# A change to a kernel

A Trainium2 kernel in raw Bass. Each change is traced through the code before it is run; then its result is given, and at the end why.

## The inputs

From the reference program:

~~~python
kernel_name = 'mk_seq_preln_d2_jaxref_r8_4417a1'
~~~

The reference program's inputs, by name, type and shape:

~~~text
L0_attn_x: float32 [2, 1024, 128]
L0_attn_ln1_g: float32 [2, 128]
L0_attn_ln1_b: float32 [2, 128]
L0_attn_ln2_g: float32 [2, 128]
L0_attn_ln2_b: float32 [2, 128]
L0_attn_wq: float32 [2, 128, 128]
L0_attn_bq: float32 [2, 128]
L0_attn_wk: float32 [2, 128, 128]
L0_attn_bk: float32 [2, 128]
L0_attn_wv: float32 [2, 128, 128]
L0_attn_bv: float32 [2, 128]
L0_attn_wo: float32 [2, 128, 128]
L0_attn_w1: float32 [2, 128, 512]
L0_attn_b1: float32 [2, 512]
L0_attn_w2: float32 [2, 512, 128]
L0_ffn_wqkv: float32 [2, 128, 1536]
L0_ffn_q_scale: float32 [2, 64]
L0_ffn_k_scale: float32 [2, 64]
L0_ffn_wo: float32 [2, 512, 128]
L0_ffn_ln_g: float32 [2, 128]
L0_ffn_ln_b: float32 [2, 128]
L0_ffn_w1: float32 [2, 128, 682]
L0_ffn_b1: float32 [2, 682]
L0_ffn_w2: float32 [2, 341, 128]
L0_ffn_b2: float32 [2, 128]
L1_attn_qkv_w: float32 [128, 384]
L1_attn_qkv_b: float32 [384]
L1_attn_rq_w: float32 [128, 32]
L1_attn_rq_b: float32 [32]
L1_attn_rkv_w: float32 [128, 64]
L1_attn_rkv_b: float32 [64]
L1_attn_rout_w: float32 [32, 128]
L1_attn_rout_b: float32 [128]
L1_attn_out_w: float32 [128, 128]
L1_attn_out_b: float32 [128]
L1_attn_gl_w: float32 [8, 1]
L1_attn_gr_w: float32 [8, 1]
L1_ffn_Wr: float32 [128, 64]
L1_ffn_br: float32 [64]
L1_ffn_Wup: float32 [64, 128, 32]
L1_ffn_bup: float32 [64, 32]
L1_ffn_Wgate: float32 [64, 128, 32]
L1_ffn_bgate: float32 [64, 32]
L1_ffn_Wdown: float32 [64, 32, 128]
L1_ffn_bdown: float32 [64, 128]
~~~

## The kernel

This version passes the check below. Parts that the changes do not touch are left out, as marked.

~~~python
from collections import namedtuple
from contextlib import ExitStack
import numpy as np
import concourse.bass as bass
from concourse import mybir
P = 128
T = 2048
SEQ = 1024
NB = T // SEQ
NT = T // P
TPS = SEQ // P
CH = 512
NCH = T // CH
# ... lines 14 to 20 left out
E = 64
# ... lines 22 to 31 left out
U16 = mybir.dt.uint16
# ... lines 33 to 36 left out
def build(nc, a, out):
    ctx = ExitStack()
    with ctx, nc.allow_non_contiguous_dma(reason="biases as columns, one element per partition"):
        uses = {}
        def sb(name, shape, dt=F32, stack=ctx):
            uses[name] = uses.get(name, 0) + 1
            return stack.enter_context(nc.sbuf_tensor(name if uses[name] == 1 else f"{name}_{uses[name]}", shape, dt))
        groups = {}
        def sems(phase, names, stack=ctx):
            if (phase, stack) not in groups:
                groups[phase, stack] = [stack.enter_context(nc.semaphore(f"{phase}_{n}")) for n in names.split()]
            return groups[phase, stack]
        def clear(group):
            nums = sorted(s.num for s in group)
            first = nums[0]
            for n, after in zip(nums, nums[1:] + [None]):
                if after != n + 1:
                    nc.gpsimd.sem_clear(range(first, n + 1))
                    first = after
        def chain(eng, sem, base=0):
# ... lines 57 to 62 left out
        psb = ctx.enter_context(nc.psum_tensor("psb", [P, 8, CH], F32))
        X = sb("X", [P, T])
        H = sb("H", [P, T])
        XL = sb("XL", [P, T])
# ... lines 67 to 69 left out
        warm = sb("warm", [P, 1])
        centre = sb("centre", [P, P])
        centres = [sb(f"centre{i}", [P, P]) for i in range(2)]
        eps = sb("eps", [P, 1])
        bank = [psb[:, i, :] for i in range(8)]
        def cs(c):
            return slice(c * CH, (c + 1) * CH)
        loaded, turned, kept, made = sems("start", "loaded turned kept made")
# ... lines 78 to 81 left out
                def _(sp):
                    sp.dma_start(ident[:], a["c_ident"]).then_inc(loaded, 16)
                    sp.dma_start(xtok[:], a["L0_attn_x"].rearrange("b (n p) d -> p (b n) d", p=P)).then_inc(loaded, 16)
# ... lines 85 to 101 left out
                def _(pe):
                    pe.wait_ge(loaded, 32)
                    for c in range(NCH):
                        for j in range(4):
                            last = pe.transpose(psb[:, c, j * P:(j + 1) * P], xtok[:, 4 * c + j, :], ident[:])
                        last.then_inc(turned, 1)
            clear([loaded, turned, kept, made])
        Stage = namedtuple("Stage", "flags fetch side multiply activate combine")
        def layer_norm(tag, src, dst, gain=None, bias=None, loads=None, shift=False, add=None, shifted=None, then=None):
            g = loaded, moved, centred, squared, held, var_rdy, std_rdy, inv, spread, scaled, normed = sems(
                f"norm{'even' if int(tag[1:]) % 2 == 0 else 'odd'}", "loaded moved centred squared held var_rdy std_rdy inv spread scaled normed")
            with ExitStack() as st:
# ... lines 114 to 116 left out
                with nc.Block() as block:
                    if loads is not None:
                        @block.sync
                        def _(sp):
                            sp.wait_ge(loaded, loads(sp, loaded))
                    if then is not None:
                        @block.sync
                        def _(sp):
                            then.fetch(sp)
                        if then.side is not None:
                            @block.gpsimd
                            def _(pool):
                                then.side(pool)
                    @block.tensor
                    def _(pe):
# ... lines 132 to 146 left out
                        def distribute(c):
                            pe.wait_ge(inv, c // 2 + 1)
                            if c >= 2:
                                pe.wait_ge(scaled, c - 1)
                            for j in range(4):
                                t = 4 * c + j
                                last = pe.matmul(psb[:, 6 + c % 2, j * P:(j + 1) * P], rstd[:, t:t + 1].broadcast_to([P, P]), ident[:], start=True, stop=True)
                            last.then_inc(spread, 1)
                        if add is not None:
# ... lines 156 to 160 left out
                        deviate(2)
                        average(1)
                        deviate(3)
                        average(2)
                        distribute(0)
# ... lines 166 to 172 stand in the diff
                        if shifted is not None:
                            for i in range(6):
                                pe.matmul(psb[:, 0, 0:P], centre[:], ident[:], start=True, stop=True)
                    @block.scalar
                    def _(act):
                        act.activation(warm[:], eps[:, 0:1], ACT.Sqrt)
# ... lines 179 to 181 left out
                        def root(h):
                            act.wait_ge(var_rdy, 2 * h + 2)
                            act.activation(rstd[:, 8 * h:8 * h + 8], psb[:, 4 + h, 0:8], ACT.Sqrt, bias=eps[:, 0:1]).then_inc(std_rdy, 1)
# ... lines 185 to 190 left out
                        def finish(c):
                            act.wait_ge(scaled, c + 1)
                            act.activation(dst[:, cs(c)], dst[:, cs(c)], ACT.Identity, bias=bias).then_inc(normed, 1)
# ... lines 194 to 198 left out
                        if shifted is not None:
                            for c in range(NCH):
                                act.wait_ge(scaled, c + 1)
                                shift_upper(act, dst, shifted, c)
                    if shifted is not None:
                        @block.gpsimd
                        def _(pool):
                            for c in range(NCH):
                                pool.wait_ge(scaled, c + 1)
                                shift_lower(pool, dst, shifted, c)
                    @block.vector
                    def _(dve):
# ... lines 211 to 213 left out
                        def hold(c):
# ... lines 215 to 217 left out
                            else:
                                dve.tensor_scalar(xc[:, cs(c)], bank[c], gain, None, ALU.mult).then_inc(held, 1)
                        def scale(c):
                            dve.wait_ge(spread, c + 1)
                            dve.wait_ge(held, c + 1)
                            dve.tensor_tensor(dst[:, cs(c)], xc[:, cs(c)], psb[:, 6 + c % 2, :], ALU.mult).then_inc(scaled, 1)
# ... lines 224 to 243 left out
            g = summed, added = sems("project", "summed added")
            with nc.Block() as block:
                @block.tensor
                def _(pe):
                    for c in range(NCH):
                        for j, w in enumerate(weights):
                            last = pe.matmul(bank[c], w, sources[j][:, cs(c)], start=(j == 0), stop=(j == len(weights) - 1))
                        last.then_inc(summed, 1)
                @block.vector
                def _(dve):
                    for c in range(NCH):
                        dve.wait_ge(summed, c + 1)
                        dve.tensor_tensor(dst[:, cs(c)], dst[:, cs(c)], bank[c], ALU.add).then_inc(added, 1)
# ... lines 257 to 277 left out
                    def _(sp):
                        sp.wait_ge(loaded, loads(sp, loaded))
                    @block.gpsimd
                    def _(pool):
                        for u in range(NU):
                            p = pr[:, u % NP, :]
                            pool.wait_ge(exped, u + 1)
                            pool.wait_ge(inverted, u + 1)
                            pool.tensor_tensor(p, p, rs[:, u % 2:u % 2 + 1].broadcast_to([P, SEQ]), ALU.mult).then_inc(scaled, 1)
# ... lines 287 to 386 left out
        def window_attention(tag, Q, K, V, VS, masks, prs, pt, scale, weights, dst):
# ... lines 388 to 393 left out
            with ExitStack() as st:
# ... lines 395 to 403 left out
                with nc.Block() as block:
                    @block.gpsimd
                    def _(pool):
                        for n in range(NG):
                            p = prs[n % NP]
                            pool.wait_ge(inverted, n + 1)
                            pool.wait_ge(exped, n + 1)
                            pool.tensor_tensor(p, p, rs[:, n % 2, :].unsqueeze(2).broadcast_to([P, HW, P]), ALU.mult).then_inc(scaled, 1)
                    @block.tensor
                    def _(pe):
                        def scores(n):
# ... lines 415 to 423 left out
                            for k in range(HW // 2):
                                for odd in range(2):
                                    for h in range(2):
# ... lines 427 to 429 left out
                                        last = pe.matmul(psb[64 * odd:64 * odd + 64, 2 * (n % 2) + h, k * P:(k + 1) * P], Q[r, j, q:q + 64],
                                                         K[r, j, o:o + P], start=False, stop=True, tile_position=(64 * h, 64 * odd),
                                                         skip_group_check=True)
# ... lines 433 to 455 left out
                        def project(c):
                            pe.wait_ge(exped, NG - 1 + c // 2)
                            pe.wait_ge(normed, 4 * c + 4)
                            for j, w in enumerate(weights):
                                last = pe.matmul(bank[c], w, Q[:, j, cs(c)], start=(j == 0), stop=(j == len(weights) - 1), skip_group_check=True)
                            last.then_inc(summed, 1)
# ... lines 462 to 499 left out
                        def add(c):
                            dve.wait_ge(summed, c + 1)
                            dve.tensor_tensor(dst[:, cs(c)], dst[:, cs(c)], bank[c], ALU.add).then_inc(added, 1)
# ... lines 503 to 633 left out
        def local_attention(tag, K, QM, VM, MT, masks, minus, ident2, halves, scale, result, bias, acc):
# ... lines 635 to 638 left out
            with ExitStack() as st:
# ... lines 640 to 646 left out
                with nc.Block() as block:
# ... lines 648 to 664 left out
                    def _(pe):
# ... lines 666 to 691 left out
                        def mix(k):
# ... lines 693 to 696 left out
                            for u in range(2):
                                h = 2 * half + u
                                for c in range(2):
                                    for j in range(4):
                                        r = slice(64 * c, 64 * c + 64)
                                        last = pe.matmul(vview(n, c)[32 * j:32 * j + 32, half, :], VM[r, n, h * P + 32 * j:h * P + 32 * j + 32],
                                                         pt[r, k % NP, j, u, :], start=(h == 0), stop=(h == 3), tile_position=(64 * c, 32 * j),
                                                         skip_group_check=True)
# ... lines 705 to 713 left out
                    def _(act):
                        for k in range(NG):
                            for side in range(2):
                                two = slice(2 * side, 2 * side + 2)
                                act.wait_ge(scored, 2 * k + side + 1)
                                if k >= NP:
                                    act.wait_ge(mixed, k - NP + 1)
                                act.activation(pt[:, k % NP, two, :, :], sview[:, two, :, :], ACT.Exp, scale=scale).then_inc(exped, 1)
                    @block.vector
                    def _(dve):
                        def add(n):
                            dve.wait_ge(mixed, 2 * n + 2)
                            for c in range(2):
                                w = BROAD if (n + 1) % TPS else P - 64 * c
                                x = acc[:, :, n * P + 64 * c:n * P + 64 * c + w]
                                if c:
                                    dve.wait_ge(added, 2 * n + 1)
                                dve.tensor_tensor(x, x, vview(n, c)[:, :, 0:w], ALU.add).then_inc(added, 1)
                        def norm(n):
                            own, total = (both[:, n % 2, i, :] for i in range(2))
# ... lines 734 to 752 left out
        fst = ctx.enter_context(ExitStack())
# ... lines 754 to 804 left out
        HEADS, DH = 2, 64
        with ExitStack() as st:
# ... lines 807 to 830 left out
            for l in range(LAYERS):
                with ExitStack() as sa:
# ... lines 833 to 841 left out
                    with ExitStack() as sc:
                        qf = sb("A_qf", [P, 2, CH], stack=sc)
                        kf = sb("A_kf", [P, 2, CH], stack=sc)
                        def fetch(sp):
                            sp.wait_ge(loaded, issue(sp, loaded, ffn_weights(l)))
                        def multiply(pe, ready, distribute):
# ... lines 848 to 863 left out
                        def combine(dve, scale):
# ... lines 865 to 886 left out
                        def side(pool):
# ... lines 888 to 891 left out
                        def activate(act, finish):
# ... lines 893 to 906 left out
                        layer_norm("n1", H, XL, g1[:, 0:1], b1n[:, 0:1],
                                   then=Stage(g, fetch, side, multiply, activate, combine))
# ... lines 909 to 912 left out
                g = loaded, hid_rdy, sloped, sig_rdy, hid_out, sum_rdy, added, tabled = sems("A4", "loaded hid_rdy sloped sig_rdy hid_out sum_rdy added tabled", st)
                with ExitStack() as sa:
                    sg = sb("A_sg", [P, 2, CH], stack=sa)
                    hb = sb("A_hb", [P, 2, CH], stack=sa)
                    def fetch(sp):
                        if l + 1 < LAYERS:
                            sp.wait_ge(loaded, issue(sp, loaded, attention_weights(l + 1)))
                    def side(pool):
                        rope_tables(pool, tabled)
                    def multiply(pe, ready, distribute):
# ... lines 923 to 927 left out
                        for u in range(4 * NCH):
                            c, j = divmod(u, 4)
                            if j == 0:
                                pe.wait_ge(ready, c + 1)
                            if u >= 4:
                                pe.wait_ge(hid_out, u - 3)
                            pe.matmul(bank[u % 4], w1[:, j * P:(j + 1) * P], XL[:, cs(c)], start=True, stop=True).then_inc(hid_rdy, 1)
# ... lines 935 to 939 left out
                    def activate(act, finish):
# ... lines 941 to 943 left out
                        for u in range(4 * NCH):
# ... lines 945 to 947 left out
                            act.activation(sg[:, u % 2, :], bank[u % 4], ACT.Sigmoid, bias=bhs[:, u % 4:u % 4 + 1],
                                           scale=1.702).then_inc(sig_rdy, 1)
                            if u < 3:
                                finish(1 + u)
                    def combine(dve, scale):
                        dve.tensor_scalar(bhs[:], bh[:], 1.702, None, ALU.mult).then_inc(sloped, 1)
                        def add(c):
                            dve.wait_ge(sum_rdy, 4 * c + 4)
                            dve.tensor_tensor(H[:, cs(c)], H[:, cs(c)], bank[4 + c], ALU.add).then_inc(added, 1)
                        scale(2)
                        for u in range(4 * NCH):
                            if u == 1:
                                scale(3)
# ... lines 961 to 964 left out
                                                     in1=sg[:, u % 2, :], op0=ALU.add, op1=ALU.mult).then_inc(hid_out, 1)
                            if u >= 5 and u % 4 == 1:
                                add(u // 4 - 1)
                        add(NCH - 1)
                    layer_norm("n2", H, XL, g2[:, 0:1], b2n[:, 0:1],
# ... lines 970 to 975 stand in the diff
                with ExitStack() as sa:
                    QT = sb("F_Q", [P, 4, T], stack=sa)
                    KT = sb("F_K", [P, 4, P + T], stack=sa)
                    V = sb("F_V", [P, NT, HEADS, DH], stack=sa)
                    VS = sb("F_VS", [P, NT, HEADS, DH], stack=sa)
                    g = (loaded, zeroed, staged, made, squared, v_kept, summed, rooted, inv, roped, unit, turned, q_kept, k_kept,
                         dstep, v_moved) = sems("F1", "loaded zeroed staged made squared v_kept summed rooted inv roped unit "
                                                "turned q_kept k_kept dstep v_moved", st)
                    with ExitStack() as sc, nc.Block() as block:
                        hs = XL
# ... lines 986 to 993 left out
                        def _(sp, l=l):
                            issue(sp, loaded, hidden_weights(l))
                            for n in range(NT):
                                sp.wait_ge(v_kept, n + 1)
                                if n + 1 < NT:
                                    sp.dma_start(VS[0:HALF, n + 1, :, :], V[HALF:P, n, :, :]).then_inc(v_moved, 16)
                                sp.dma_start(VS[HALF:P, n, :, :], V[0:HALF, n, :, :]).then_inc(v_moved, 16)
                            sp.wait_ge(loaded, 16 * (6 + 2 * len(FFN_BLOCKS)))
                            sp.wait_ge(v_moved, 16 * (2 * NT - 1))
                        @block.gpsimd
                        def _(pool):
# ... lines 1005 to 1007 left out
                            pool.memset(VS[0:HALF, 0, :, :], 0.0).then_inc(zeroed, 1)
                            def finish(n, o, first):
# ... lines 1010 to 1013 left out
                                pool.tensor_tensor(rs[:, o, :].rearrange("p (h d) -> p h d", d=DH), rs[:, o, :].rearrange("p (h d) -> p h d", d=DH),
                                                   rn[:, o, :].unsqueeze(2).broadcast_to([P, 2 * HEADS, DH]), ALU.mult).then_inc(unit, 1)
# ... lines 1016 to 1080 left out
                        def _(act):
                            def stage(n, o):
                                act.activation(hst[:, o, :], hs[:, ds(n * P, P)], ACT.Copy).then_inc(staged, 1)
                            def tile(n, o, first, last):
# ... lines 1085 to 1088 left out
                                act.activation(V[:, ds(n, 1), :, :].rearrange("p o h d -> p (o h d)"), bank[4], ACT.Copy).then_inc(v_kept, 1)
# ... lines 1090 to 1093 left out
                            def keep(n):
                                act.wait_ge(turned, n + 1)
                                act.activation(QT[:, :, ds(n * P, P)], bank[5].rearrange("p (j n) -> p j n", n=P), ACT.Copy).then_inc(q_kept, 1)
                                act.activation(KT[:, :, ds(P + n * P, P)], bank[6].rearrange("p (j n) -> p j n", n=P), ACT.Copy).then_inc(k_kept, 1)
                            act.activation(warm[:], eps[:, 0:1], ACT.Sqrt)
                            act.wait_ge(zeroed, 1)
# ... lines 1100 to 1113 left out
                    clear(g)
                    window_attention("F2", QT, KT, V, VS, mask, [u.rearrange("p (w n) -> p w n", n=P) for u in (XL[:, 0:2 * CH], XL[:, 2 * CH:T])]
                                     + [raw[:, o, :, :].rearrange("p s (w n) -> p (s w) n", n=P) for o in range(2)],
                                     tab[:, :, :, :].rearrange("p o s (w n) -> p o (s w) n", n=P), 8.0,
                                     [F_wo[:, j, :] for j in range(4)], H)
# ... lines 1119 to 1124 stand in the diff
                    NJ = len(FFN_BLOCKS)
                    NU = NCH * NJ
                    def fetch(sp):
                        if more:
                            issue(sp, drawn, table_parts(l + 1))
                            sp.wait_ge(loaded, issue(sp, loaded, window_weights(l + 1)))
                    def side(pool):
                        pool.wait_ge(drawn, 16 * 3)
                        rope_tables(pool, tabled)
                        pool.wait_ge(tabled, 1)
# ... lines 1135 to 1140 stand in the diff
                            m = FFN_BLOCKS[j][1]
                            pe.wait_ge(hid_out, u + 1)
                            pe.matmul(bank[4 + c], F_w2[0:m, j, :], hb[0:m, u % 2, :], start=(j == 0), stop=(j == NJ - 1)).then_inc(sum_rdy, 1)
                        for u in range(NU):
                            c, j = divmod(u, NJ)
                            o, m = FFN_BLOCKS[j]
                            if j == 0:
                                pe.wait_ge(ready, c + 1)
                            if u >= 2:
                                pe.wait_ge(hid_out, u - 1)
                            pe.matmul(psb[0:m, 2 * (u % 2), :], F_w1[:, FFN_HID + o:FFN_HID + o + m], XL[:, cs(c)], start=True, stop=True).then_inc(g_rdy, 1)
                            pe.matmul(psb[0:m, 2 * (u % 2) + 1, :], F_w1[:, o:o + m], XL[:, cs(c)], start=True, stop=True).then_inc(a_rdy, 1)
                            if u in (0, 1):
                                distribute(2 + u)
# ... lines 1155 to 1157 left out
                        if more:
                            for _ in range(10):
                                pe.matmul(psb[:, 0, 0:P], centre[:], ident[:], start=True, stop=True)
                    def activate(act, finish):
                        act.activation(warm[:], eps[:, 0:1], ACT.Gelu)
                        finish(0)
                        for u in range(NU):
# ... lines 1165 to 1169 left out
                            act.activation(gl[0:m, u % 2, :], psb[0:m, 2 * (u % 2), :], ACT.Gelu, bias=bag[0:m, 3 + j:4 + j]).then_inc(gelu_rdy, 1)
# ... lines 1171 to 1175 left out
                        if more:
                            act.wait_ge(added, NCH)
                            shift_upper(act, H, XL, NCH - 1)
                    def combine(dve, scale):
                        def add(c):
                            dve.wait_ge(sum_rdy, NJ * c + NJ)
                            dve.scalar_tensor_tensor(out=H[:, cs(c)], in0=bank[4 + c], scalar=bo[:, 0:1], in1=H[:, cs(c)],
                                                     op0=ALU.add, op1=ALU.add).then_inc(added, 1)
                            if more and c % 2 == 0:
                                dve.memset(XL[P // 2:P, c * CH:c * CH + 1], 0.0)
                        scale(2)
                        for u in range(NU):
                            j = u % NJ
                            m = FFN_BLOCKS[j][1]
                            if u == 1:
                                scale(3)
                            dve.wait_ge(gelu_rdy, u + 1)
                            dve.wait_ge(a_rdy, u + 1)
                            if u >= 2:
                                dve.wait_ge(sum_rdy, u - 1)
                            dve.scalar_tensor_tensor(out=hb[0:m, u % 2, :], in0=psb[0:m, 2 * (u % 2) + 1, :], scalar=bag[0:m, j:j + 1],
                                                     in1=gl[0:m, u % 2, :], op0=ALU.add, op1=ALU.mult).then_inc(hid_out, 1)
                            if u > NJ and u % NJ == 1:
# ... lines 1199 to 1206 stand in the diff
        with ExitStack() as st:
            wqkv = sb("G_wqkv", [P, 3 * P], stack=st)
            wrq = sb("G_wrq", [P, LD], stack=st)
            wrkv = sb("G_wrkv", [P, 2 * LD], stack=st)
            wrout = sb("G_wrout", [P, P], stack=st)
            wout = sb("G_wout", [P, P], stack=st)
            bqkv = sb("G_bqkv", [P, 3], stack=st)
            brq = sb("G_brq", [P, 1], stack=st)
            brkv = sb("G_brkv", [P, 2], stack=st)
            brout, bout, gl, gr = (sb(f"G_c{n}", [P, 1], stack=st) for n in range(4))
            rows = sb("G_rows", [P, 8], stack=st)
# ... lines 1218 to 1227 stand in the diff
                         (brout[:], a["L1_attn_rout_b"].rearrange("(p o) -> p o", o=1)),
                         (bout[:], a["L1_attn_out_b"].rearrange("(p o) -> p o", o=1))]
                for c in range(NCH):
                    r = slice(LD * c, LD * c + LD)
                    parts += [(wrout[r, :], a["L1_attn_rout_w"]), (brq[r, :], a["L1_attn_rq_b"].rearrange("(p o) -> p o", o=1)),
                              (brkv[r, :], a["L1_attn_rkv_b"].rearrange("(j p) -> p j", p=LD))]
# ... lines 1234 to 1319 stand in the diff
            g = (loaded, pooled, rq_rdy, proj, rq_out, keyed, valued, scored, maxed, split, turned, moved, rescored, exped, mixed,
                 inverted, normed, emptied) = sems(
                "G3", "loaded pooled rq_rdy proj rq_out keyed valued scored maxed split turned moved rescored exped mixed "
                "inverted normed emptied", st)
            with ExitStack() as sa, nc.Block() as block:
                lbits = sb("G_lbits", [P, P + TPS * 2 * LAT + 2 * P], BF16, stack=sa)
                own = sb("G_lown", [P, 2, LD], stack=sa)
                pool_t = sb("G_pool", [P, NB, 2, LAT], stack=sa)
                rq = sb("G_rq", [P, CH], stack=sa)
                rk = sb("G_rk", [P, NB * LAT], stack=sa)
                rkz = sb("G_rkz", [P, NB, LH, LAT], stack=sa)
                rvz = sb("G_rvz", [P, NB, 2, LD], stack=sa)
# ... lines 1332 to 1334 left out
                mt = sb("G_lmt", [P, CH], BF16, stack=sa)
                pr = sb("G_lpr", [P, 2, T], stack=sa)
                inv = sb("G_linv", [P, CH], stack=sa)
# ... lines 1338 to 1341 left out
                def _(sp):
                    sp.dma_start(lbits[:].bitcast(U16), a["c_lbits"]).then_inc(loaded, 16)
                    sp.dma_start(own[:], a["c_lown"].rearrange("p (o n) -> p o n", o=2)).then_inc(loaded, 16)
                @block.gpsimd
                def _(pool):
                    pool.memset(parts[:], 0.0).then_inc(emptied, 1)
                @block.vector
                def _(dve):
# ... lines 1350 to 1355 left out
                    dve.tensor_scalar(rk[:], psb[:, 5, 0:NB * LAT], brkv[:, 0:1], None, ALU.add).then_inc(keyed, 1)
                    dve.wait_ge(keyed, 1)
                    dve.tensor_tensor(rkz[:, :, :, :], rk[:, :].rearrange("p (b l) -> p b l", b=NB).unsqueeze(2).broadcast_to([P, NB, LH, LAT]),
                                      rows[:, 0:LH].unsqueeze(1).unsqueeze(3).broadcast_to([P, NB, LH, LAT]), ALU.mult).then_inc(keyed, 1)
                    dve.wait_ge(loaded, 32)
                    dve.wait_ge(proj, 2)
                    dve.tensor_tensor(rvz[:, :, :, :], psb[:, 6, 0:NB * LD].rearrange("p (b n) -> p b n", b=NB).unsqueeze(2).broadcast_to([P, NB, 2, LD]),
                                      own[:, :, :].unsqueeze(1).broadcast_to([P, NB, 2, LD]), ALU.mult).then_inc(valued, 1)
# ... lines 1364 to 1389 left out
                def _(pe):
# ... lines 1391 to 1441 left out
                    for o in range(2):
                        pe.wait_ge(exped, o + 1)
                        for i in range(2):
                            for c in range(NCH):
                                w = own[:, o, :] if i else rvz[:, c // 2, o, :]
                                last = pe.matmul(psb[lane(c), i, :], w, pr[:, o, cs(c)], start=(o == 0), stop=(o == 1),
                                                 tile_position=(0, LD * c), skip_group_check=True)
                    last.then_inc(mixed, 1)
                @block.scalar
                def _(act):
                    act.wait_ge(rq_rdy, 1)
                    act.activation(rq[:], bank[4], ACT.Identity, bias=brq[:, 0:1]).then_inc(rq_out, 1)
                    for o in range(2):
                        act.wait_ge(rescored, o + 1)
                        act.activation(pr[:, o, :], psb[:, 4 * o:4 * o + 4, :].rearrange("p c n -> p (c n)"), ACT.Exp, scale=DH ** -0.5).then_inc(exped, 1)
            clear(g)
            g = rem_rdy, rem, gate_rdy, gate, diff, prod, mixd, out_rdy, added = sems("G4", "rem_rdy rem gate_rdy gate diff prod mixd out_rdy added", st)
            with ExitStack() as sa, nc.Block() as block:
                R = sb("G_R", [P, T], stack=sa)
                gt = sb("G_gt", [P, T], stack=sa)
                D = sb("G_D", [P, T], stack=sa)
                @block.tensor
                def _(pe):
                    for c in range(NCH):
# ... lines 1466 to 1502 stand in the diff
            wr = sb("M_wr", [P, E], stack=st)
            br = sb("M_br", [P, E], stack=st)
            qi = sb("M_qi", [P, 2, NT], stack=st)
            tri = sb("M_tri", [P, P], stack=st)
# ... lines 1507 to 1520 left out
            def issue(sp, sem, parts):
                for d, s in parts:
                    sp.dma_start(d, s).then_inc(sem, 16)
                return 16 * len(parts)
            layer_norm("n6", X, XL, loads=lambda sp, sem: issue(
                sp, sem, [(wr[:], a["L1_ffn_Wr"]), (br[:], a["L1_ffn_br"].rearrange("(o e) -> o e", o=1).broadcast_to([P, E])),
# ... lines 1527 to 1531 left out
            g = (loaded, load0, load1, load2, up_rdy, gate_rdy, silu, gated, built, logit, soft, shifted, exped, scored, turned, lower, upper, kept,
                 compared, ended, summed, spread, less, tied, counted, rstep, folded, chosen, split, based) = sems(
# ... lines 1534 to 1563 left out
            with ExitStack() as sa, nc.Block() as block:
# ... lines 1565 to 1582 left out
                def _(sp):
                    issue(sp, load[2], up_weights(2, 2))
                    issue(sp, loaded, [(bd[:], a["L1_ffn_bdown"])] + down_weights(0, 0) + down_weights(1, 1))
                    for b in range(3, EBLK):
                        sp.wait_ge(gated, (b - 2) * NCH)
                        issue(sp, load[b % 3], up_weights(b, b % 3))
                    sp.wait_ge(loaded, 16 * 5)
                @block.tensor
                def _(pe):
# ... lines 1592 to 1626 left out
                    for m in range(NT):
                        pe.wait_ge(less, m + 1)
                        for n in range(m + 1, NT):
                            pe.matmul(psb[:, 3, n:n + 1], less_b[:, m % 2, n * P:(n + 1) * P], onesb[:], start=(m == 0 and n == 1), stop=False,
                                      skip_group_check=True)
                        pe.wait_ge(tied, m + 1)
                        pe.matmul(psb[:, 3, m:m + 1], tied_b[:, m % 2, :], onesb[:], start=False, stop=(m == NT - 1),
                                  skip_group_check=True).then_inc(counted, 1)
# ... lines 1635 to 1684 left out
                def _(pool):
# ... lines 1686 to 1690 left out
                    for r in range(2):
                        rows = slice(r * E, (r + 1) * E)
# ... lines 1693 to 1811 left out
                def _(pool):
                    pool.memset(every[:], 1.0).then_inc(built, 1)
                @block.sync
                def _(sp):
                    with sp.Fori(1, PAIRS) as i:
                        for o in range(2):
                            sp.wait_ge(down_n, (2 * i + o - 1) * NCH)
                            issue(sp, load[o], down_weights(2 * i + o, o))
# ... lines 1820 to 1899 left out
            def _(pe):
                for c in range(NCH):
                    for j in range(4):
                        n = 4 * c + j
                        last = pe.transpose(psb[:, c, j * P:(j + 1) * P], X[:, n * P:(n + 1) * P], ident[:])
                    last.then_inc(turned, 1)
            @block.vector
            def _(dve):
                for c in range(NCH):
                    dve.wait_ge(turned, c + 1)
                    dve.tensor_copy(xtok[:, 4 * c:4 * c + 4, :], bank[c].rearrange("p (j n) -> p j n", n=P)).then_inc(kept, 1)
            @block.sync
            def _(sp):
                o = out.rearrange("b (n p) d -> p (b n) d", p=P)
                for c in range(NCH):
                    sp.wait_ge(kept, c + 1)
                    sp.dma_start(o[:, 4 * c:4 * c + 4, :], xtok[:, 4 * c:4 * c + 4, :]).then_inc(stored, 16)
                sp.wait_ge(stored, 16 * NCH)
def constants():
# ... lines 1919 to 1948 left out
    own = (x >= i) & (x < P + i)
    row = np.arange(P)[:, None]
    parts = [np.where(own[:, ends], f(0), f(NEG))]
# ... lines 1952 to 1959 left out
    parts = [((np.arange(P)[None, :] // POOL == g) & (g < 8)).astype(f)]
# ... lines 1961 to 1994 left out
~~~

## The check

Each version is built for the chip and then run in the instruction-level simulator with its race detector on. The run must end, and the outputs must be finite and agree with the reference within bounds. A version can fail by a data race, a semaphore race, a deadlock, NaN or inf, wrong values, a read of memory that it has not written, or a refusal by the build. The simulator fills memory that was never written with NaN and refuses most reads of bytes that still belong to an earlier tile.

## Change 1, to the kernel above

~~~diff
--- before.py
+++ after.py
@@ -166,7 +166,7 @@
                         average(3)
                         distribute(1)
                         if then is not None:
-                            then.multiply(pe, normed, distribute)
+                            then.multiply(pe, scaled if gain is None else normed, distribute)
                         else:
                             distribute(2)
                             distribute(3)
@@ -970,6 +970,8 @@
                                then=Stage(g, fetch, side if l + 1 == LAYERS else None, multiply, activate, combine))
         HEADS, DH = 8, 64
         HD = HEADS * DH
+        GH = 8
+        gst = ctx.enter_context(ExitStack())
         with ExitStack() as st:
             layer_norm("n3", X, H, add=H, shifted=XL)
             for l in range(LAYERS):
@@ -1119,6 +1121,9 @@
                 g = loaded, drawn, a_rdy, g_rdy, gelu_rdy, hid_out, sum_rdy, added, tabled = sems(
                     "F4", "loaded drawn a_rdy g_rdy gelu_rdy hid_out sum_rdy added tabled", st)
                 more = l + 1 < LAYERS
+                if not more:
+                    VM = sb("G_V", [P, NT, 4 * (P + GH)], stack=gst)
+                    MT = sb("G_MT", [P, NB, SEQ + P], BF16, stack=gst)
                 with ExitStack() as sa:
                     gl = sb("F_gl", [P, 2, CH], stack=sa)
                     hb = sb("F_hb", [P, 2, CH], stack=sa)
@@ -1135,6 +1140,14 @@
                         for c in range(NCH):
                             pool.wait_ge(added, c + 1)
                             shift_lower(pool, H, XL, c)
+                    def clean(pool):
+                        for c in range(NCH):
+                            pool.memset(VM[:, 4 * c:4 * c + 4, :], 0.0).then_inc(tabled, 1)
+                        pool.wait_ge(tabled, NCH)
+                        for h in range(4):
+                            e = (h + 2) % 4
+                            pool.memset(VM[:, :, h * P:(h + 1) * P].rearrange("p n (q d) -> p n q d", q=4)[:, :, :, e * GH:(e + 1) * GH], 1.0)
+                        pool.memset(MT[:, :, SEQ:SEQ + P], 0.0)
                     def multiply(pe, ready, distribute):
                         def down(u):
                             c, j = divmod(u, NJ)
@@ -1199,8 +1212,7 @@
                                 add(u // NJ - 1)
                         add(NCH - 1)
                     layer_norm("n4", H, XL, lg[:, 0:1], lb[:, 0:1], shift=True,
-                               then=Stage(g, fetch, side if more else None, multiply, activate, combine))
-        fst.close()
+                               then=Stage(g, fetch, side if more else clean, multiply, activate, combine))
         HEADS, DH = 16, 8
         LH = 4
         LD = LH * DH
@@ -1218,10 +1230,9 @@
             same = sb("G_same", [P, P], stack=st)
             GL = sb("G_GL", [P, P], stack=st)
             GR = sb("G_GR", [P, P], stack=st)
-            LT = sb("G_LT", [P, T], stack=st)
-            acc = sb("G_acc", [P, 2, T], stack=st)
+            LT = H
             LO = sb("G_LO4", [P, CH], stack=st)
-            def loads(sp, sem):
+            def weights():
                 parts = [(wqkv[:], a["L1_attn_qkv_w"]), (wrq[:], a["L1_attn_rq_w"]), (wrkv[:], a["L1_attn_rkv_w"]),
                          (wout[:], a["L1_attn_out_w"]), (rows[:], a["c_rows"]), (same[:], a["c_same"]),
                          (bqkv[:], a["L1_attn_qkv_b"].rearrange("(j p) -> p j", p=P)),
@@ -1234,86 +1245,77 @@
                 for t, n in ((gl, "gl_w"), (gr, "gr_w")):
                     for h in range(HEADS):
                         parts.append((t[h * DH:(h + 1) * DH, :], a[f"L1_attn_{n}"]))
-                for d, s in parts:
-                    sp.dma_start(d, s).then_inc(sem, 16)
-                return 16 * len(parts)
-            layer_norm("n5", X, XL, loads=loads, add=H)
+                return parts
             with ExitStack() as sa:
-                QN = sb("G_Q", [P, T], stack=sa)
                 KN = sb("G_KN", [P, T], stack=sa)
                 QM = sb("G_QM", [P, 4, T + P], stack=sa)
-                KM = sb("G_K", [P, 4, NB, P + SEQ], stack=sa)
-                VM = sb("G_V", [P, NT, 4 * (P + DH)], stack=sa)
-                MT = sb("G_MT", [P, NB, SEQ + P], BF16, stack=sa)
                 bits = sb("G_bits", [P, 64 + 4 * WIDE + 256 + 256 + 128], BF16, stack=sa)
-                g = loaded, qk_rdy, q_out, k_out, v_rdy, v_out, zeroed, masked = sems(
-                    "G1", "loaded qk_rdy q_out k_out v_rdy v_out zeroed masked", st)
-                with nc.Block() as block:
-                    @block.sync
-                    def _(sp):
-                        sp.dma_start(bits[:].bitcast(U16), a["c_bits"]).then_inc(loaded, 16)
-                        sp.wait_ge(loaded, 16)
-                    @block.tensor
-                    def _(pe):
-                        for c in range(NCH):
-                            o = 4 * (c % 2)
-                            for i, out_ in enumerate((q_out, k_out)):
-                                if c >= 2:
-                                    pe.wait_ge(out_, c - 1)
-                                pe.matmul(bank[o + i], wqkv[:, i * P:(i + 1) * P], XL[:, cs(c)], start=True, stop=True).then_inc(qk_rdy, 1)
+                sk = sa.enter_context(ExitStack())
+                QN = sb("G_Q", [P, T], stack=sk)
+                KM = sb("G_K", [P, 4, NB, P + SEQ], stack=sk)
+                g = loaded, qk_rdy, q_out, k_out, v_rdy, v_out, masked = sems("G1", "loaded qk_rdy q_out k_out v_rdy v_out masked", st)
+                parts = weights() + [(bits[:].bitcast(U16), a["c_bits"])]
+                LOADED = 16 * len(parts)
+                def fetch(sp):
+                    for d, s in parts:
+                        sp.dma_start(d, s).then_inc(loaded, 16)
+                    sp.wait_ge(loaded, LOADED)
+                def multiply(pe, ready, distribute):
+                    pe.wait_ge(loaded, LOADED)
+                    for c in range(NCH):
+                        o = 3 * (c % 2)
+                        pe.wait_ge(ready, c + 1)
+                        for i, out_ in enumerate((q_out, k_out)):
                             if c >= 2:
-                                pe.wait_ge(v_out, 4 * (c - 1))
-                            for j in range(4):
-                                last = pe.matmul(psb[:, o + 3, j * P:(j + 1) * P], XL[:, (4 * c + j) * P:(4 * c + j + 1) * P],
-                                                 wqkv[:, 2 * P:3 * P], start=True, stop=True)
-                            last.then_inc(v_rdy, 1)
-                    @block.vector
-                    def _(dve):
-                        for c in range(NCH):
-                            b, x = divmod(c * CH, SEQ)
-                            dve.wait_ge(k_out, c + 1)
-                            for h in range(4):
-                                dve.tensor_scalar(KM[:, h, b, P + x:P + x + CH], KN[:, cs(c)], rows[:, h:h + 1], None, ALU.mult)
-                            for h in range(2, 4):
-                                last = dve.tensor_scalar(QM[:, h, cs(c)], QN[:, cs(c)], rows[:, h:h + 1], None, ALU.mult)
-                            last.then_inc(masked, 1)
+                                pe.wait_ge(out_, c - 1)
+                            pe.matmul(bank[o + i], wqkv[:, i * P:(i + 1) * P], XL[:, cs(c)], start=True, stop=True).then_inc(qk_rdy, 1)
                             if c == 0:
-                                dve.tensor_scalar(GL[:], same[:], gl[:, 0:1], None, ALU.mult)
-                                dve.tensor_scalar(GR[:], same[:], gr[:, 0:1], None, ALU.mult)
-                    @block.gpsimd
-                    def _(pool):
-                        for c in range(NCH):
-                            pool.memset(VM[:, 4 * c:4 * c + 4, :], 0.0).then_inc(zeroed, 1)
-                        for c in range(NCH):
-                            pool.wait_ge(q_out, c + 1)
-                            pool.tensor_tensor(QM[:, 0:2, cs(c)], QN[:, cs(c)].unsqueeze(1).broadcast_to([P, 2, CH]),
-                                               rows[:, 0:2].unsqueeze(2).broadcast_to([P, 2, CH]), ALU.mult)
-                        pool.wait_ge(zeroed, NCH)
+                                distribute(2 + i)
+                        if c >= 2:
+                            pe.wait_ge(v_out, 4 * (c - 1))
+                        for j in range(4):
+                            last = pe.matmul(psb[:, o + 2, j * P:(j + 1) * P], XL[:, (4 * c + j) * P:(4 * c + j + 1) * P],
+                                             wqkv[:, 2 * P:3 * P], start=True, stop=True)
+                        last.then_inc(v_rdy, 1)
+                def combine(dve, scale):
+                    scale(2)
+                    scale(3)
+                    dve.memset(KM[:, :, :, 0:P], 0.0)
+                    dve.memset(QM[:, :, T:T + P], 0.0)
+                    dve.wait_ge(loaded, LOADED)
+                    for c in range(NCH):
+                        b, x = divmod(c * CH, SEQ)
+                        dve.wait_ge(q_out, c + 1)
+                        for h in range(1, 4):
+                            dve.tensor_scalar(QM[:, h, cs(c)], QN[:, cs(c)], rows[:, h:h + 1], None, ALU.mult)
+                        dve.wait_ge(k_out, c + 1)
                         for h in range(4):
-                            e = (h + 2) % 4
-                            pool.memset(VM[:, :, h * P:(h + 1) * P].rearrange("p n (q d) -> p n q d", q=4)[:, :, :, e * DH:(e + 1) * DH], 1.0)
-                        pool.memset(KM[:, :, :, 0:P], 0.0)
-                        pool.memset(QM[:, :, T:T + P], 0.0)
-                        pool.memset(MT[:, :, SEQ:SEQ + P], 0.0)
-                    @block.scalar
-                    def _(act):
-                        for c in range(NCH):
-                            o = 4 * (c % 2)
-                            act.wait_ge(qk_rdy, 2 * c + 1)
-                            act.activation(QN[:, cs(c)], bank[o], ACT.Identity, bias=bqkv[:, 0:1]).then_inc(q_out, 1)
-                            act.wait_ge(qk_rdy, 2 * c + 2)
-                            act.activation(KN[:, cs(c)], bank[o + 1], ACT.Identity, bias=bqkv[:, 1:2]).then_inc(k_out, 1)
-                            act.wait_ge(v_rdy, c + 1)
-                            act.wait_ge(zeroed, c + 1)
-                            for j in range(4):
-                                own = VM[:, 4 * c + j, :].rearrange("p (h n) -> p h n", h=4)[:, :, 0:P].rearrange("p h (q n) -> p h q n", q=4)[:, :, :, 0:DH]
-                                act.activation(own, psb[:, o + 3, j * P:(j + 1) * P].rearrange("p (q h d) -> p h q d", q=4, h=4), ACT.Copy).then_inc(v_out, 1)
-                clear(g)
+                            last = dve.tensor_scalar(KM[:, h, b, P + x:P + x + CH], KN[:, cs(c)], rows[:, h:h + 1], None, ALU.mult)
+                        last.then_inc(masked, 1)
+                    dve.tensor_scalar(GL[:], same[:], gl[:, 0:1], None, ALU.mult)
+                    dve.tensor_scalar(GR[:], same[:], gr[:, 0:1], None, ALU.mult)
+                def activate(act, finish):
+                    act.wait_ge(loaded, LOADED)
+                    for c in range(NCH):
+                        o = 3 * (c % 2)
+                        act.wait_ge(qk_rdy, 2 * c + 1)
+                        act.activation(QN[:, cs(c)], bank[o], ACT.Identity, bias=bqkv[:, 0:1]).then_inc(q_out, 1)
+                        act.wait_ge(qk_rdy, 2 * c + 2)
+                        act.activation(KN[:, cs(c)], bank[o + 1], ACT.Identity, bias=bqkv[:, 1:2]).then_inc(k_out, 1)
+                        act.wait_ge(v_rdy, c + 1)
+                        for j in range(4):
+                            own = VM[:, 4 * c + j, :].rearrange("p (h n) -> p h n", h=4)[:, :, 0:P].rearrange("p h (q n) -> p h q n", q=4)[:, :, :, 0:DH]
+                            act.activation(own, psb[:, o + 2, j * P:(j + 1) * P].rearrange("p (q h d) -> p h q d", q=4, h=4), ACT.Copy).then_inc(v_out, 1)
+                        act.wait_ge(q_out, c + 1)
+                        act.activation(QM[:, 0, cs(c)], QN[:, cs(c)], ACT.Identity, scale=rows[:, 0:1])
+                layer_norm("n5", X, XL, add=H, then=Stage(g, fetch, None, multiply, activate, combine))
                 at = [0, 64, 64 + 4 * WIDE]
                 at += [at[2] + 256, at[2] + 512]
                 local_maxima("G2", QN, KM, bits[:, 0:64].rearrange("p (e n) -> p e n", e=2),
                              lambda v: v.rearrange("p u (e x) -> p u e x", x=32)[:, :, 0:5:4, :],
                              bits[:, at[1]:at[2]].rearrange("p (c x) -> p c x", c=4), MT)
+                sk.close()
+                acc = sb("G_acc", [P, 2, T], stack=sa)
                 ident2 = bits[:, at[4]:at[4] + 128].rearrange("p (e n) -> p e n", e=2)
                 local_attention("G2", KN, QM, VM, MT, bits[:, at[2]:at[3]].rearrange("p (v e n) -> p v e n", v=2, e=2),
                                 bits[:, at[3]:at[4]].rearrange("p (h n) -> p h n", h=4), ident2, rows[:, 4:8], DH ** -0.5, LT, bqkv[:, 2:3], acc[:])
@@ -1466,37 +1468,49 @@
                         r = slice(LD * c, LD * c + LD)
                         pe.matmul(bank[c], wrout[r, :], LO[r, :], start=True, stop=True, tile_position=(LD * c, 0), skip_group_check=True).then_inc(rem_rdy, 1)
                     for c in range(NCH):
-                        pe.wait_ge(rem, c + 1)
-                        pe.matmul(bank[4 + c], GL[:], LT[:, cs(c)], start=True, stop=False)
-                        pe.matmul(bank[4 + c], GR[:], R[:, cs(c)], start=False, stop=True).then_inc(gate_rdy, 1)
-                    for c in range(NCH):
+                        pe.matmul(bank[4 + c], GL[:], LT[:, cs(c)], start=True, stop=False, skip_group_check=True)
+                    def project(c):
                         pe.wait_ge(mixd, c + 1)
                         pe.matmul(bank[c], wout[:], D[:, cs(c)], start=True, stop=True).then_inc(out_rdy, 1)
+                    for c in range(NCH):
+                        pe.wait_ge(rem, c + 1)
+                        pe.matmul(bank[4 + c], GR[:], R[:, cs(c)], start=False, stop=True, skip_group_check=True).then_inc(gate_rdy, 1)
+                        if c >= 2:
+                            project(c - 2)
+                    project(2)
+                    project(3)
+                @block.scalar
+                def _(act):
+                    act.activation(warm[:], eps[:, 0:1], ACT.Sigmoid)
+                    for c in range(NCH):
+                        act.wait_ge(rem_rdy, c + 1)
+                        act.activation(R[:, cs(c)], bank[c], ACT.Identity, bias=brout[:, 0:1]).then_inc(rem, 1)
+                    for c in range(NCH):
+                        act.wait_ge(gate_rdy, c + 1)
+                        act.activation(gt[:, cs(c)], bank[4 + c], ACT.Sigmoid).then_inc(gate, 1)
                 @block.vector
                 def _(dve):
                     for c in range(NCH):
-                        dve.wait_ge(rem_rdy, c + 1)
-                        dve.tensor_scalar(R[:, cs(c)], bank[c], brout[:, 0:1], None, ALU.add).then_inc(rem, 1)
-                    dve.wait_ge(rem, NCH)
-                    for c in range(NCH):
-                        dve.tensor_tensor(D[:, cs(c)], LT[:, cs(c)], R[:, cs(c)], ALU.subtract).then_inc(diff, 1)
-                    dve.wait_ge(diff, NCH)
-                    for c in range(NCH):
-                        dve.wait_ge(gate, c + 1)
-                        dve.tensor_tensor(D[:, cs(c)], D[:, cs(c)], gt[:, cs(c)], ALU.mult).then_inc(prod, 1)
-                    for c in range(NCH):
-                        dve.wait_ge(prod, c + 1)
-                        dve.tensor_tensor(D[:, cs(c)], D[:, cs(c)], R[:, cs(c)], ALU.add).then_inc(mixd, 1)
-                    for c in range(NCH):
+                        dve.wait_ge(rem, c + 1)
+                        dve.scalar_tensor_tensor(out=D[:, cs(c)], in0=LT[:, cs(c)], scalar=brout[:, 0:1], in1=bank[c],
+                                                 op0=ALU.subtract, op1=ALU.subtract).then_inc(diff, 1)
+                    def add(c):
                         dve.wait_ge(out_rdy, c + 1)
                         dve.scalar_tensor_tensor(out=X[:, cs(c)], in0=bank[c], scalar=bout[:, 0:1], in1=X[:, cs(c)],
                                                  op0=ALU.add, op1=ALU.add).then_inc(added, 1)
-                @block.scalar
-                def _(act):
                     for c in range(NCH):
-                        act.wait_ge(gate_rdy, c + 1)
-                        act.activation(gt[:, cs(c)], bank[4 + c], ACT.Sigmoid).then_inc(gate, 1)
+                        dve.wait_ge(diff, c + 1)
+                        dve.wait_ge(gate, c + 1)
+                        dve.tensor_tensor(D[:, cs(c)], D[:, cs(c)], gt[:, cs(c)], ALU.mult).then_inc(prod, 1)
+                        dve.wait_ge(prod, c + 1)
+                        dve.tensor_tensor(D[:, cs(c)], D[:, cs(c)], R[:, cs(c)], ALU.add).then_inc(mixd, 1)
+                        if c >= 2:
+                            add(c - 2)
+                    add(2)
+                    add(3)
             clear(g)
+        gst.close()
+        fst.close()
         BIG = 3e38
         PAIRS = EBLK // 2
         with ExitStack() as st:
~~~

### Trace

1. The diff in order.
 - Norm PE: `then.multiply` receives `scaled` when `gain is None`, otherwise `normed`.
 - `GH = 8` and stack `gst` are new. In the last layer `VM` and `MT` are allocated in `gst`.
 - `clean` on Pool fills `VM` and the `MT` tail during n4, counting on `tabled`.
 - `fst.close()` moves behind G4, after `gst.close()`.
 - `LT = H`; `acc` moves after `sk.close()`.
 - n5 absorbs the G1 block as a Stage: fetch, multiply (banks 0 to 5), combine, activate.
 - G4 is reordered: R on ScalarE, D from PSUM, projections interleaved.

2. Ready semaphore. With no gain, does anything still touch XL after `scaled`? `scale(c)` writes `dst[:, cs(c)]` and increments `scaled`. `finish` is the step that rewrites dst and increments `normed`, and the new `activate` never calls it. So chunk c of XL is final at scaled c+1, and `pe.wait_ge(ready, c + 1)` orders the read. The act lines that choose between `activate` and `finish` are left out, so the call for a gainless norm is not visible.

3. n5 PE, first trips. At c=0, o=0: wait scaled 1, write bank 0, distribute(2) (waits inv 2, scaled 1), write bank 1, distribute(3) (waits inv 2, scaled 2), then V in bank 2. At c=1: banks 3, 4, 5 after scaled 2. Could a `hold` still be reading banks 1 to 3? Hold's visible branch is a VectorE read of `bank[c]`; the schedule of holds is left out. F4's visible multiply writes banks 0 and 1 after one ready count, and banks 2 and 3 after distribute(2), which waits inv 2. Here bank 1 also follows distribute(2), bank 2 follows distribute(3), and bank 3 follows scaled 2, so the new waits are no weaker in VectorE's progress. If squares are read from PSUM elsewhere, PE has already passed average(3) before multiply. The printed lines raise no conflict.

4. Banks 4 and 5. Root reads `psb[:, 4 + h, 0:8]`. Inv 2 rests on std_rdy for both halves by the names; PE passed inv 2 in distribute(2), before c=1 writes 4 and 5. Spread lives in 6 and 7, which multiply never uses. No overlap.

5. Reuse. At c=2 bank 0 waits q_out 1, bank 1 waits k_out 1, bank 2 waits v_out 4. The four copies of chunk 0 make exactly 4. At c=3 the values are 2, 2, 8. These are right for two-slot rotation.

6. Deadlock in n5? PE needs scaled 2 for distribute(3); `scale(1)` needs spread 2, issued by distribute(1) earlier. PE c=2 needs scaled 3; combine begins with scale(2), needing spread 3 from distribute(2). Act's only waits in `activate` are loaded, qk_rdy, v_rdy and its own q_out. There is no cycle.

7. DMA data. `LOADED = 16 * len(parts)` counts all DMAs, bits included; SP, PE, VectorE and ScalarE all wait for the full value. The Trainium skill on DMA states that only the full count means all data landed, and a full total satisfies that. `loaded` is G1's in the closures; layer_norm's is a local name. Reads of wqkv, bqkv, rows, same, gl and gr are all behind it.

8. Writers of QM, KM. QM heads 1 to 3 come from VectorE after q_out c+1, head 0 from ScalarE after its own q_out c+1. The tail `T:T+P` is a disjoint memset. KM gets `0:P` by memset and `P + x` onwards by four heads after k_out. Both halves, b=0 and 1, x=0 and 512, are covered. The tile is complete at the block end.

9. VM and MT. Size: 16*544*4 = 34816 bytes for VM, 2*1152*2 = 4608 for MT. `clean` zeroes four slices, waits tabled 4, then writes the ones strips; e=2,3,0,1 for h=0..3. `GH` equals the later DH, since HEADS, DH are still 8, 64 there. The ACT copies in n5 lost `zeroed`; does anything replace it? The fills happen in n4's block, which ends before n5's block starts, so a block boundary separates them. The own positions (h*136+32q+0:8) and strips are those of the removed code. MT's tail is zeroed before local_maxima.

10. Stack order. VM is allocated after F1/F2's `sa` has closed, with st open. The visible uses of that st are semaphores. F4's sa opens and closes above gst; the G tensors open and close above it too; then gst, then fst. `sk` sits above KN, QM and bits and closes before acc is allocated. The nesting is consistent.

11. Space. Before the change the G attention held VM, MT, QM, KM, QN, KN, LT and acc together. LT (8 KiB) is gone and acc (16 KiB) no longer overlaps QN and KM (8 + 36 KiB). Against that, fst stays live and n5's scratch now coincides with QM and KM. fst's contents, WIDE and the norm scratch are left out, so no total can be formed.

12. LT = H. n5 reads H through `add=H`; local_attention writes it in a later block. n6 normalises X without add. Does acc depend on the removed lines for its first value? No removed line writes acc and local_maxima never received it, so its initialisation is in unprinted local_attention code, unaffected.

13. G4 values. R = bank + brout. D = (LT − brout) − bank = LT − R, the same difference. In1 is the only PSUM tensor input, which the Trainium skill's PSUM page permits for VectorE. VectorE waits rem c+1, so ScalarE has finished bank c before VectorE reads it.

14. G4 order. PE opens banks 4 to 7 with GL, then GR with start=False; each is its own bank, so no other start clears the bits. PE runs GR0, GR1, GR2, project0, GR3, project1, project2, project3. project0 needs mixd 1: gate 1 needs GR0 and all four rem, which need only rem_rdy. VectorE c=2 needs gate 3 from GR2, issued before project0; then add(0) needs out_rdy 1. c=3 needs gate 4 from GR3, after project0, already enabled. project(c) overwrites bank c after mixd c+1, and mixd c+1 follows diff c+1. No cycle and no overlap.

15. Weighing. No certain fault emerged. Remaining exposure is space with fst retained and the unseen hold schedule. The riskiest new access is the V matmul into bank 2 at c=0, covered by distribute(3)'s `pe.wait_ge(scaled, c - 1)` together with its inv wait. The forecast is a pass.

Verdict before the run: it passes the check (chance of passing: 77 in 100).

### Result

The version passed the check. It also gave the right result on a Trainium2 chip.

## Why change 1 passed

A near version failed with a data race:

~~~text
PsumBankConflict: PSUM bank conflict (core 0): Activation READ(psb) and the earlier DVE READ(psb) both use PSUM bank 0, partitions 0-31, and nothing orders them: the earlier instruction is DVE instruction #1089 and engine Activation is only synchronized with DVE instructions through #1088.
[cut]
~~~

From that version to this one:

~~~diff
--- before.py
+++ after.py
@@ -1492,5 +1492,5 @@
                 def _(dve):
                     for c in range(NCH):
-                        dve.wait_ge(rem_rdy, c + 1)
+                        dve.wait_ge(rem, c + 1)
                         dve.scalar_tensor_tensor(out=D[:, cs(c)], in0=LT[:, cs(c)], scalar=brout[:, 0:1], in1=bank[c],
                                                  op0=ALU.subtract, op1=ALU.subtract).then_inc(diff, 1)
@@ -1504,5 +1504,4 @@
                         dve.tensor_tensor(D[:, cs(c)], D[:, cs(c)], gt[:, cs(c)], ALU.mult).then_inc(prod, 1)
                         dve.wait_ge(prod, c + 1)
-                        dve.wait_ge(rem, c + 1)
                         dve.tensor_tensor(D[:, cs(c)], D[:, cs(c)], R[:, cs(c)], ALU.add).then_inc(mixd, 1)
                         if c >= 2:
~~~

It holds because G4 puts the two readers of bank c in order. ScalarE now reads `bank[c]` to form R and increments `rem`. VectorE reads the same bank in `in1=bank[c]` for D, and waits first with `dve.wait_ge(rem, c + 1)`. That increment sits on the ScalarE activation itself, so bank c has been read before VectorE starts on it.

The near version had `dve.wait_ge(rem_rdy, c + 1)` there. Both engines then waited only for the same matmul, and nothing ordered the two reads. Its message names an Activation READ and a DVE READ of psb bank 0, partitions 0-31. These are likely the c=0 pair: R's activation and D's `scalar_tensor_tensor`. The later `dve.wait_ge(rem, c + 1)` before the R add protected R's SBUF data only; the moved wait now covers that too, since VectorE has already waited for rem 4 by then.

The deciding rule is in the message and in the Trainium skill's PSUM page: two different engines on one bank and 32-partition quadrant collide, reads against reads included. The page reports ScalarE-read with VectorE-read raising the error on trn2, so the near version would probably harm a chip run (not run there). The passing version gave the right result on the chip.

The trace in hindsight. The forecast was right. Step 13 decided it: "VectorE waits rem c+1, so ScalarE has finished bank c before VectorE reads it" is the line the near version lacked. Step 15 ranked another place, the V matmul into bank 2, as the riskiest, and left this read pair out.

Step 14 is true in "VectorE c=2 needs gate 3 from GR2, issued before project0": the loop issues GR2 and then project(0), and the listed order "GR0, GR1, GR2, project0, GR3, project1, project2, project3" agrees with it. 

Steps 2, 3 and 12 rested on left-out lines (act's finish calls, the hold schedule, acc's first value), and step 11 formed no total. The pass settles these for this build: space sufficed and no conflict or unwritten read arose.

To carry over. When a change makes a second engine read a PSUM bank that another engine also reads, check for a wait on the first reader's own completion; a shared wait on the matmul leaves the two reads unordered.
